# Rotation of the tensor engine's software pipeline: prologue, loop body, loop bounds and offset registers

A Trainium2 kernel in raw Bass, reviewed for correctness before it was run.

## The reference

~~~python
import numpy as np
import jax
import jax.numpy as jnp
def _softmax(x, axis=-1):
    return jax.nn.softmax(x, axis=axis)
def _gelu(x):
    return jax.nn.gelu(x, approximate=True)
def _silu(x):
    return jax.nn.silu(x)
def _sigmoid(x):
    return jax.nn.sigmoid(x)
def _layernorm(x, axis=-1, eps=1e-05):
    m = jnp.mean(x, axis=axis, keepdims=True)
    v = jnp.var(x, axis=axis, keepdims=True)
    return (x - m) / jnp.sqrt(v + eps)
def _scatter_add(tgt, idx, src, axis=0):
    return tgt.at[idx].add(src)
def _segment_sum(src, seg, n):
    return jax.ops.segment_sum(src, seg, n)
kernel_name = 'mk_cond_seq_d1_seqx_r4_b6d1be'
def setup_inputs(seed: int=0):
    np.random.seed(seed)
    _w = jnp.asarray
    def _rec_inputs():
        import jax
        import jax.numpy as jnp
        _rk = jax.random.key(seed)
        x = -1.528e-05 + 0.9999 * jax.random.normal(jax.random.fold_in(_rk, 1), (64, 64, 512), jnp.float32)
        _lenS = 64 - jax.random.randint(jax.random.fold_in(_rk, 7), (64,), 0, max(1, 64 // 4) + 1, jnp.int32)
        _lenS2 = 64 - jax.random.randint(jax.random.fold_in(_rk, 8), (64,), 0, max(1, 64 // 4) + 1, jnp.int32)
        itok_B_1_2 = jax.random.randint(jax.random.fold_in(_rk, 11), (64,), 1, 3, jnp.int32)
        return (x, itok_B_1_2)
    x, itok_B_1_2 = _rec_inputs()
    def _L0_cond_setup():
        import jax, jax.numpy as jnp
        import numpy as np
        B, S, H = (8, 512, 512)
        BN = 256
        E = 3
        LN_EPS = 1e-05
        key = jax.random.key(seed)
        ks = jax.random.split(key, 8)
        stream = jax.random.randint(ks[0], (B,), 0, E, dtype=jnp.int32)
        hidden_states = jax.random.normal(ks[1], (B, S, H), dtype=jnp.float32)
        W_down = jax.random.normal(ks[2], (E, H, BN), dtype=jnp.float32) * 0.02
        b_down = jnp.zeros((E, BN), dtype=jnp.float32)
        W_up = jax.random.normal(ks[3], (E, BN, H), dtype=jnp.float32) * 0.02
        b_up = jnp.zeros((E, H), dtype=jnp.float32)
        ln_w = jnp.ones((E, H), dtype=jnp.float32)
        ln_b = jnp.zeros((E, H), dtype=jnp.float32)
        return {'stream': stream, 'hidden_states': hidden_states, 'W_down': W_down, 'b_down': b_down, 'W_up': W_up, 'b_up': b_up, 'ln_w': ln_w, 'ln_b': ln_b}
    _L0_cond_all = _L0_cond_setup()
    _L0_cond_in = {k: v for k, v in _L0_cond_all.items() if k in ('W_down', 'b_down', 'W_up', 'b_up', 'ln_w', 'ln_b')}
    del _L0_cond_all
    return {'x': x, 'itok_B_1_2': itok_B_1_2, 'L0_cond_W_down': _L0_cond_in['W_down'], 'L0_cond_b_down': _L0_cond_in['b_down'], 'L0_cond_W_up': _L0_cond_in['W_up'], 'L0_cond_b_up': _L0_cond_in['b_up'], 'L0_cond_ln_w': _L0_cond_in['ln_w'], 'L0_cond_ln_b': _L0_cond_in['ln_b']}
def reference(x, itok_B_1_2, L0_cond_W_down, L0_cond_b_down, L0_cond_W_up, L0_cond_b_up, L0_cond_ln_w, L0_cond_ln_b):
    import jax
    import jax.numpy as jnp
    def _L0_cond_ref(stream, hidden_states, W_down, b_down, W_up, b_up, ln_w, ln_b):
        import jax, jax.numpy as jnp
        import numpy as np
        B, S, H = (8, 512, 512)
        BN = 256
        E = 3
        LN_EPS = 1e-05
        Wd = W_down[stream]
        bd = b_down[stream]
        Wu = W_up[stream]
        bu = b_up[stream]
        g = ln_w[stream]
        b = ln_b[stream]
        residual = hidden_states
        h = jnp.einsum('bsh,bhk->bsk', hidden_states, Wd) + bd[:, None, :]
        h = jax.nn.gelu(h, approximate=False)
        h = jnp.einsum('bsk,bkh->bsh', h, Wu) + bu[:, None, :]
        h = residual + h
        mean = jnp.mean(h, axis=-1, keepdims=True)
        var = jnp.mean(jnp.square(h - mean), axis=-1, keepdims=True)
        h = (h - mean) * jax.lax.rsqrt(var + LN_EPS)
        return h * g[:, None, :] + b[:, None, :]
    x = _L0_cond_ref(itok_B_1_2, x, L0_cond_W_down, L0_cond_b_down, L0_cond_W_up, L0_cond_b_up, L0_cond_ln_w, L0_cond_ln_b)
    return x
_drawn_inputs = setup_inputs
def setup_inputs(seed=0):
    import zlib
    import numpy as np
    out = dict(_drawn_inputs(seed))
    spreads = {'L0_cond_b_down': (0.0, 0.413),
     'L0_cond_b_up': (0.0, 0.1),
     'L0_cond_ln_w': (1.0, 0.2),
     'L0_cond_ln_b': (0.0, 0.1)}
    factors = {}
    for name, (base, spread) in spreads.items():
        noise = np.random.default_rng([zlib.crc32(name.encode()), seed]).standard_normal(out[name].shape)
        drawn = base * np.exp(spread * noise) if base else spread * noise
        out[name] = jnp.asarray(drawn.astype(out[name].dtype))
    for name, factor in factors.items():
        out[name] = (out[name] * factor).astype(out[name].dtype)
    return out
~~~

## The kernel before

This version passed the check below.

~~~python
from contextlib import ExitStack
import numpy as np
import concourse.bass as bass
from concourse import mybir
P = 128
F32 = mybir.dt.float32
F32R = mybir.dt.float32r
I32 = mybir.dt.int32
ALU = mybir.AluOpType
ACT = mybir.ActivationFunctionType
SEQS, SEQ, H = 64, 64, 512
E, BN = 3, 256
EPS = 1e-5
PER_TILE = P // SEQ
TILES = SEQS // PER_TILE + (E - 1) // 2
SLOTS = TILES * PER_TILE
HC, BC = H // P, BN // P
RING = 4
DUMP = SEQS
OUT_SEQS = SEQS + E + 1
C_SLOT = 0
C_STEP = C_SLOT + SLOTS
C_BEFORE = C_STEP + E + 1
C_ONES = C_BEFORE + SEQS
C_SEQ = C_ONES + SEQS
C_DUMP = C_SEQ + 1
C_ALL = C_DUMP + SLOTS
T_LOAD = 0
T_STORE = SLOTS
T_OFF = 2 * SLOTS + 1
T_ALL = T_OFF + TILES + 2
def constants():
    c = np.zeros((SEQS, C_ALL), np.float32)
    c[:, C_SLOT:C_SLOT + SLOTS] = np.arange(SLOTS)
    c[:, C_STEP:C_STEP + E + 1] = [-1e30, *range(1, E), 1e30]
    c[:, C_BEFORE:C_BEFORE + SEQS] = np.triu(np.ones((SEQS, SEQS)), 1)
    c[:, C_ONES:C_ONES + SEQS] = 1
    c[:, C_SEQ] = np.arange(SEQS)
    c[:, C_DUMP:C_DUMP + SLOTS] = DUMP + E * (1 - np.arange(SLOTS) % 2)
    return c
def steps(eng, registers, step, first, last, loop):
    for t in range(first, RING * loop[0]):
        step(t, t % RING, t // RING, registers(t, 1), 0)
    with eng.Fori(loop[0], loop[1]) as r:
        regs = registers(r * RING, RING)
        for k in range(RING):
            step(r * RING + k, k, r, regs, k)
    for t in range(RING * loop[1], last + 1):
        step(t, t % RING, t // RING, registers(t, 1), 0)
def held(t, low=0, high=10**9):
    return not isinstance(t, int) or low <= t <= high
def build(nc, x, stream, w_down, b_down, w_up, b_up, ln_w, ln_b, const, identity, out):
    with ExitStack() as ctx:
        def sb(name, shape, dt=F32):
            return ctx.enter_context(nc.sbuf_tensor(name, shape, dt))
        def ps(name):
            return ctx.enter_context(nc.psum_tensor(name, [P, 512], F32))
        def sem(name):
            return ctx.enter_context(nc.semaphore(name))
        cst = sb("cst", [SEQS, C_ALL])
        ident = sb("ident", [P, P])
        wd_raw = sb("wd_raw", [P, E, HC, BN])
        wu_raw = sb("wu_raw", [P, E, BC, H])
        wd = sb("wd", [P, HC, E, 2 * BN], F32R)
        wu_hi = sb("wu_hi", [P, BC, E, H], F32R)
        wu_lo = sb("wu_lo", [P, BC, E, H], F32R)
        bd_all = sb("bd_all", [P, E, H])
        bu_all = sb("bu_all", [P, E * H])
        lnw_all = sb("lnw_all", [P, E * H])
        lnb_all = sb("lnb_all", [P, E * H])
        xs = [sb(f"x{k}", [P, H]) for k in range(RING)]
        xT_hi = [sb(f"xT_hi{k}", [P, H], F32R) for k in range(2)]
        xT_lo = [sb(f"xT_lo{k}", [P, H], F32R) for k in range(2)]
        xb = [sb(f"xb{k}", [P, H]) for k in range(RING)]
        g = [sb(f"g{k}", [P, BN]) for k in range(2)]
        gT_hi = [sb(f"gT_hi{k}", [P, BN], F32R) for k in range(2)]
        gT_lo = [sb(f"gT_lo{k}", [P, BN], F32R) for k in range(2)]
        ys = [sb(f"y{k}", [P, H]) for k in range(RING)]
        res = [sb(f"res{k}", [P, H]) for k in range(RING)]
        hb = [sb(f"hb{k}", [P, BN]) for k in range(2)]
        row_sum = [sb(f"row_sum{k}", [P, 1]) for k in range(RING)]
        minus_mean = [sb(f"minus_mean{k}", [P, 1]) for k in range(RING)]
        square = sb("square", [P, H])
        square_sum = [sb(f"square_sum{k}", [P, 1]) for k in range(RING)]
        warm = sb("warm", [P, 1])
        var_eps = [sb(f"var_eps{k}", [P, 1]) for k in range(RING)]
        rstd = [sb(f"rstd{k}", [P, 1]) for k in range(RING)]
        shift = [sb(f"shift{k}", [P, 1]) for k in range(RING)]
        minus_half = sb("minus_half", [P, 1])
        s_idx = sb("s_idx", [SEQS, 1], I32)
        s_wrap = sb("s_wrap", [SEQS, 1], I32)
        s_ge = sb("s_ge", [SEQS, E + 1])
        s_hot = sb("s_hot", [SEQS, E])
        s_up_i = sb("s_up_i", [SEQS, E], I32)
        s_pad_i = sb("s_pad_i", [SEQS, E], I32)
        s_prod = sb("s_prod", [SEQS, 2 * E])
        s_pos = sb("s_pos", [SEQS, 2])
        s_place = sb("s_place", [SEQS, SLOTS])
        s_row = sb("s_row", [1, 3, SLOTS])
        table = sb("table", [1, T_ALL], I32)
        xT_ps = [ps(f"xT_ps{k}") for k in range(2)]
        h_ps = [ps(f"h_ps{k}") for k in range(2)]
        gT_ps = [ps(f"gT_ps{k}") for k in range(2)]
        y_ps = [ps(f"y_ps{k}") for k in range(2)]
        rank_ps, slot_ps = h_ps[0], h_ps[1]
        stream_in = sem("stream_in")
        const_in = sem("const_in")
        ident_in = sem("ident_in")
        wd_in = [sem(f"wd_in{e}") for e in range(E)]
        wu_in = [sem(f"wu_in{e}") for e in range(E)]
        bd_in = sem("bd_in")
        bu_in = sem("bu_in")
        ln_in = sem("ln_in")
        x_in = [sem(f"x_in{k}") for k in range(RING)]
        stored = [sem(f"stored{k}") for k in range(RING)]
        sorting = sem("sorting")
        ranked = sem("ranked")
        loads_ready = sem("loads_ready")
        offsets_ready = sem("offsets_ready")
        stores_ready = sem("stores_ready")
        wd_hi_ready = sem("wd_hi_ready")
        wd_lo_ready = sem("wd_lo_ready")
        wu_hi_ready = sem("wu_hi_ready")
        wu_lo_ready = sem("wu_lo_ready")
        wu_lo_ready_pool = sem("wu_lo_ready_pool")
        wd_lo_ready_pool = sem("wd_lo_ready_pool")
        warmed = sem("warmed")
        half_ready = sem("half_ready")
        xT_ready = sem("xT_ready")
        xT_hi_ready = sem("xT_hi_ready")
        xT_lo_ready = sem("xT_lo_ready")
        h_ready = sem("h_ready")
        g_ready = sem("g_ready")
        gT_ready = sem("gT_ready")
        gT_hi_ready = sem("gT_hi_ready")
        gT_lo_ready = sem("gT_lo_ready")
        y_ready = sem("y_ready")
        xb_ready = sem("xb_ready")
        sum_ready = sem("sum_ready")
        hb_ready = sem("hb_ready")
        mean_ready = sem("mean_ready")
        squares_ready = sem("squares_ready")
        eps_added = sem("eps_added")
        rstd_ready = sem("rstd_ready")
        shift_ready = sem("shift_ready")
        norm_ready = sem("norm_ready")
        scaled = sem("scaled")
        scaled_dve = sem("scaled_dve")
        res_ready_dve = sem("res_ready_dve")
        res_ready = sem("res_ready")
        block = ctx.enter_context(nc.Block())
        def entries(eng, column, n, high):
            _, regs = nc.values_load_multi_w_load_instructions(
                table[0:1, bass.ds(column, n)], engines=[eng.engine], min_val=0, max_val=high,
                skip_runtime_bounds_check_because="the table's entries come from clamped experts and their ranks")
            return regs
        def offsets(eng, t, n):
            return entries(eng, t + T_OFF, n, (E - 1) * H)
        def to_all(w):
            return w.rearrange("(a e) n -> a (e n)", a=1).to_broadcast([P, w.shape[0] * w.shape[1]])
        def wait_result(eng, t):
            if isinstance(t, int) and t > LAST_POOL:
                eng.wait_ge(res_ready_dve, t - LAST_POOL)
            else:
                eng.wait_ge(res_ready, t + 1)
        LAST_POOL = TILES - 5
        LAG = 6
        def store(eng, t, k, s, seq):
            src = xb if isinstance(t, int) and t > LAST_POOL else res
            eng.dma_start(out[bass.ds(seq, 1)].rearrange("a s h -> (a s) h"),
                          src[k][s * SEQ:(s + 1) * SEQ, :]).then_inc(stored[k], 16)
        @block.sync
        def _(sp):
            sp.dma_start(s_idx[:], stream.rearrange("(b a) -> b a", a=1)).then_inc(stream_in, 16)
            for e in range(E):
                sp.dma_start(wd_raw[:, e],
                             w_down[e].rearrange("(c p) n -> p c n", p=P)).then_inc(wd_in[e], 16)
            sp.wait_ge(loads_ready, 1)
            def load(k, seqs):
                for s in range(PER_TILE):
                    sp.dma_start(xs[k][s * SEQ:(s + 1) * SEQ, :],
                                 x[bass.ds(seqs[s], 1)].rearrange("a s h -> (a s) h")).then_inc(x_in[k], 16)
            first = entries(sp, T_LOAD, RING * PER_TILE, SEQS - 1)
            load(0, first[0 * PER_TILE:])
            sp.dma_start(bd_all[:, :, 0:BN], to_all(b_down).rearrange("p (e n) -> p e n", e=E)).then_inc(bd_in, 16)
            for e in range(E):
                sp.dma_start(wu_raw[:, e],
                             w_up[e].rearrange("(c p) n -> p c n", p=P)).then_inc(wu_in[e], 16)
            load(1, first[1 * PER_TILE:])
            sp.dma_start(bu_all[:], to_all(b_up)).then_inc(bu_in, 16)
            load(2, first[2 * PER_TILE:])
            sp.dma_start(lnw_all[:], to_all(ln_w)).then_inc(ln_in, 16)
            sp.dma_start(lnb_all[:], to_all(ln_b)).then_inc(ln_in, 16)
            load(3, first[3 * PER_TILE:])
            sp.wait_ge(stores_ready, 1)
            def registers(t, n):
                loads = stores = None
                if held(t, 0, TILES - 1 - RING):
                    loads = entries(sp, (t + RING) * PER_TILE + T_LOAD, n * PER_TILE, SEQS - 1)
                if held(t, LAG, TILES - 1 + LAG):
                    stores = entries(sp, t - LAG + T_STORE, n, OUT_SEQS - 1)
                return loads, stores
            def step(t, k, r, regs, i):
                loads, stores = regs
                if held(t, 0, TILES - 1 - RING):
                    sp.wait_ge(xT_ready, t + 1)
                    sp.wait_ge(xb_ready, t + 1)
                    load(k, loads[i * PER_TILE:])
                if held(t, LAG, TILES - 1 + LAG):
                    wait_result(sp, t - LAG)
                    store(sp, t - LAG, (k - LAG) % RING, 0, stores[i])
            steps(sp, registers, step, 0, TILES - 1 + LAG, (2, (TILES - RING) // RING))
            for k in range(RING):
                sp.wait_ge(stored[k], 16 * PER_TILE * len(range(k, TILES, RING)))
        @block.tensor
        def _(pe):
            pe.wait_ge(const_in, 16)
            pe.wait_ge(sorting, SORT_HOT)
            pe.matmul(rank_ps[0:SEQS, 0:E], cst[:, C_BEFORE:C_BEFORE + SEQS], s_hot[:],
                      start=True, stop=True)
            pe.matmul(rank_ps[0:SEQS, E:2 * E], cst[:, C_ONES:C_ONES + SEQS], s_hot[:],
                      start=True, stop=True).then_inc(ranked, 1)
            pe.wait_ge(sorting, SORT_PLACE)
            for row, values in enumerate(((cst[:, C_SEQ:C_SEQ + 1],), (s_ge[:, 1:2], s_ge[:, 2:3]),
                                          (cst[:, C_ONES:C_ONES + 1],))):
                for n, v in enumerate(values):
                    last = pe.matmul(slot_ps[0:1, row * SLOTS:(row + 1) * SLOTS], v, s_place[:],
                                     start=(n == 0), stop=(n == len(values) - 1))
            last.then_inc(ranked, 1)
            pe.wait_ge(ident_in, 16)
            def transpose_x(t, k, r):
                pe.wait_ge(x_in[k], (r + 1) * (16 * PER_TILE))
                if held(t, 2):
                    pe.wait_ge(xT_lo_ready, t - 1)
                for c in range(HC):
                    last = pe.transpose(xT_ps[k % 2][:, c * P:(c + 1) * P], xs[k][:, c * P:(c + 1) * P], ident[:])
                last.then_inc(xT_ready, 1)
            def wd_of(c, part, off):
                return wd[:, c].rearrange("p e n -> p (e n)")[:, bass.ds(off + part * BN, BN)]
            def wu_of(w, c, off):
                return w[:, c].rearrange("p e n -> p (e n)")[:, bass.ds(off, H)]
            def down(t, k, off):
                hi, lo, acc = xT_hi[k % 2], xT_lo[k % 2], h_ps[k % 2][:, 0:BN]
                pe.wait_ge(xT_hi_ready, t + 1)
                for c in range(HC):
                    pe.matmul(acc, hi[:, c * P:(c + 1) * P], wd_of(c, 0, off), start=(c == 0), stop=False)
                    pe.matmul(acc, hi[:, c * P:(c + 1) * P], wd_of(c, 1, off), start=False, stop=False)
                pe.wait_ge(xT_lo_ready, t + 1)
                for c in range(HC):
                    last = pe.matmul(acc, lo[:, c * P:(c + 1) * P], wd_of(c, 0, off), start=False,
                                     stop=(c == HC - 1))
                last.then_inc(h_ready, 1)
            def transpose_g(t, k):
                pe.wait_ge(g_ready, t + 1)
                for c in range(BC):
                    last = pe.transpose(gT_ps[k % 2][:, c * P:(c + 1) * P], g[k % 2][:, c * P:(c + 1) * P], ident[:])
                last.then_inc(gT_ready, 1)
            def up(t, k, off):
                hi, lo, acc = gT_hi[k % 2], gT_lo[k % 2], y_ps[k % 2][:]
                pe.wait_ge(gT_hi_ready, t + 1)
                if held(t, 2):
                    pe.wait_ge(sum_ready, t - 1)
                for c in range(BC):
                    pe.matmul(acc, hi[:, c * P:(c + 1) * P], wu_of(wu_hi, c, off), start=(c == 0), stop=False)
                    pe.matmul(acc, hi[:, c * P:(c + 1) * P], wu_of(wu_lo, c, off), start=False, stop=False)
                pe.wait_ge(gT_lo_ready, t + 1)
                for c in range(BC):
                    last = pe.matmul(acc, lo[:, c * P:(c + 1) * P], wu_of(wu_hi, c, off), start=False,
                                     stop=(c == BC - 1))
                last.then_inc(y_ready, 1)
            transpose_x(0, 0, 0)
            pe.wait_ge(wd_hi_ready, E)
            pe.wait_ge(wd_lo_ready, E - 1)
            pe.wait_ge(wd_lo_ready_pool, 1)
            pe.wait_ge(offsets_ready, 1)
            def registers(t, n):
                return offsets(pe, t - 1, n + 1)
            def step(t, k, r, regs, i):
                if held(t, 0, TILES - 1):
                    down(t, k, regs[i + 1])
                if held(t, 0, TILES - 2):
                    transpose_x(t + 1, (k + 1) % RING, r + (k + 1) // RING)
                if held(t, 1):
                    if isinstance(t, int) and t == 1:
                        pe.wait_ge(wu_hi_ready, E)
                        pe.wait_ge(wu_lo_ready, E - 1)
                        pe.wait_ge(wu_lo_ready_pool, 1)
                    up(t - 1, (k - 1) % RING, regs[i])
                if held(t, 0, TILES - 1):
                    transpose_g(t, k)
            steps(pe, registers, step, 0, TILES, (1, TILES // RING))
        @block.scalar
        def _(act):
            def high(dst, src):
                return act.activation(dst, src, ACT.Copy)
            act.dma_start(cst[:], const).then_inc(const_in, 16)
            act.dma_start(ident[:], identity).then_inc(ident_in, 16)
            act.wait_ge(half_ready, 1)
            act.activation(warm[:], minus_half[:], ACT.Gelu)
            for e in range(E):
                act.wait_ge(wd_in[e], 16)
                high(wd[:, :, e, 0:BN], wd_raw[:, e]).then_inc(wd_hi_ready, 1)
            def split_x(t, k):
                act.wait_ge(xT_ready, t + 1)
                if held(t, 2):
                    act.wait_ge(h_ready, t - 1)
                high(xT_hi[k % 2][:], xT_ps[k % 2][:]).then_inc(xT_hi_ready, 1)
            def gelu(t, k):
                act.wait_ge(hb_ready, t + 1)
                act.activation(g[k % 2][:], hb[k % 2][:], ACT.Gelu).then_inc(g_ready, 1)
            def split_g(t, k):
                act.wait_ge(gT_ready, t + 1)
                if held(t, 2):
                    act.wait_ge(y_ready, t - 1)
                high(gT_hi[k % 2][:], gT_ps[k % 2][:, 0:BN]).then_inc(gT_hi_ready, 1)
            def variance(t, k):
                act.wait_ge(mean_ready, t + 1)
                if held(t, RING):
                    act.wait_ge(rstd_ready, t - RING + 1)
                act.activation(square[:], ys[k][:], ACT.Square, bias=minus_mean[k][:],
                               accum_out=square_sum[k][:]).then_inc(squares_ready, 1)
                act.wait_ge(squares_ready, t + 1)
                act.activation(var_eps[k][:], square_sum[k][:], ACT.Copy, bias=EPS,
                               scale=1.0 / H).then_inc(eps_added, 1)
            def normalise(t, k, r):
                act.wait_ge(shift_ready, t + 1)
                if held(t, RING):
                    act.wait_ge(stored[k], r * (16 * PER_TILE))
                act.activation(res[k][:], ys[k][:], ACT.Identity, bias=shift[k][:],
                               scale=rstd[k][:]).then_inc(norm_ready, 1)
            split_x(0, 0)
            for e in range(E):
                if e == E - 1:
                    gelu(0, 0)
                act.wait_ge(wu_in[e], 16)
                high(wu_hi[:, :, e], wu_raw[:, e]).then_inc(wu_hi_ready, 1)
            def registers(t, n):
                if held(t, LAG, TILES - 1 + LAG):
                    return entries(act, t - LAG + T_STORE + TILES, n, OUT_SEQS - 1)
            def step(t, k, r, regs, i):
                if held(t, 1, TILES - 1):
                    gelu(t, k)
                if held(t, 0, TILES - 2):
                    split_x(t + 1, (k + 1) % RING)
                if held(t, 2, TILES + 1):
                    variance(t - 2, (k - 2) % RING)
                if held(t, 0, TILES - 1):
                    split_g(t, k)
                if held(t, 4, LAST_POOL + 4):
                    normalise(t - 4, (k - 4) % RING, r + (k - 4) // RING)
                if held(t, LAG, TILES - 1 + LAG):
                    wait_result(act, t - LAG)
                    store(act, t - LAG, (k - LAG) % RING, 1, regs[i])
            steps(act, registers, step, 0, TILES - 1 + LAG, (2, TILES // RING))
        @block.vector
        def _(dve):
            done = [0]
            def then(ins):
                done[0] += 1
                ins.then_inc(sorting, 1)
                dve.wait_ge(sorting, done[0])
            dve.memset(minus_half[:], -0.5).then_inc(half_ready, 1)
            then(dve.memset(table[:], 0))
            dve.wait_ge(stream_in, 16)
            then(dve.tensor_scalar(s_wrap[:], s_idx[:], 0.0, float(E), ALU.is_lt, ALU.mult))
            then(dve.tensor_tensor(s_wrap[:], s_idx[:], s_wrap[:], ALU.add))
            dve.wait_ge(const_in, 16)
            then(dve.tensor_scalar(s_ge[:], cst[:, C_STEP:C_STEP + E + 1], s_wrap[:], None, ALU.is_le))
            then(dve.tensor_tensor(s_hot[:], s_ge[:, 0:E], s_ge[:, 1:E + 1], ALU.subtract))
            assert done[0] == SORT_HOT
            dve.wait_ge(ranked, 1)
            then(dve.tensor_scalar(s_up_i[:], rank_ps[0:SEQS, E:2 * E], float(PER_TILE - 1), None, ALU.add))
            then(dve.tensor_scalar(s_pad_i[:], s_up_i[:], 1, 1, ALU.logical_shift_right, ALU.logical_shift_left))
            then(dve.scalar_tensor_tensor(out=s_prod[:, 0:E], in0=s_hot[:], scalar=1.0, in1=rank_ps[0:SEQS, 0:E],
                                          op0=ALU.mult, op1=ALU.mult, accum_out=s_pos[:, 0:1]))
            then(dve.scalar_tensor_tensor(out=s_prod[:, E:2 * E - 1], in0=s_pad_i[:, 0:E - 1], scalar=1.0,
                                          in1=s_ge[:, 1:E], op0=ALU.mult, op1=ALU.mult,
                                          accum_out=s_pos[:, 1:2]))
            then(dve.tensor_scalar(s_place[:], cst[:, C_SLOT:C_SLOT + SLOTS], s_pos[:, 0:1], s_pos[:, 1:2],
                                   ALU.subtract, ALU.is_equal))
            assert done[0] == SORT_PLACE
            dve.wait_ge(ranked, 2)
            seq, expert, taken = (slot_ps[0:1, j * SLOTS:(j + 1) * SLOTS] for j in range(3))
            first = expert.rearrange("a (t s) -> a t s", s=PER_TILE)[:, :, 0]
            dve.tensor_copy(table[0:1, T_LOAD:T_LOAD + SLOTS], seq).then_inc(loads_ready, 1)
            dve.tensor_scalar(table[0:1, T_OFF:T_OFF + TILES], first, float(H), None,
                              ALU.mult).then_inc(offsets_ready, 1)
            row1 = s_row[:, 1, :].rearrange("a (t s) -> a t s", s=PER_TILE)
            dump = cst[0:1, C_DUMP:C_DUMP + SLOTS].rearrange("a (t s) -> a t s", s=PER_TILE)
            for s in range(PER_TILE):
                dve.tensor_tensor(row1[:, :, s], dump[:, :, s], first, ALU.add)
            then(dve.tensor_scalar(s_row[:, 0, :], taken, -1.0, 1.0, ALU.mult, ALU.add))
            then(dve.tensor_tensor(s_row[:, 2, :], s_row[:, 1, :], s_row[:, 0, :], ALU.mult))
            dve.tensor_tensor(table[0:1, T_STORE:T_STORE + SLOTS].rearrange("a (s t) -> a t s", s=PER_TILE),
                              s_row[:, 2, :].rearrange("a (t s) -> a t s", s=PER_TILE),
                              seq.rearrange("a (t s) -> a t s", s=PER_TILE), ALU.add).then_inc(stores_ready, 1)
            def low(dst, whole, high):
                return dve.tensor_tensor(dst, whole, high, ALU.subtract)
            for e in range(1, E):
                dve.wait_ge(wd_hi_ready, e + 1)
                low(wd[:, :, e, BN:2 * BN], wd_raw[:, e], wd[:, :, e, 0:BN].bitcast(F32)).then_inc(wd_lo_ready, 1)
            def split_x(t, k):
                dve.wait_ge(xT_hi_ready, t + 1)
                low(xT_lo[k % 2][:], xT_ps[k % 2][:], xT_hi[k % 2][:].bitcast(F32)).then_inc(xT_lo_ready, 1)
            def split_g(t, k):
                dve.wait_ge(gT_hi_ready, t + 1)
                low(gT_lo[k % 2][:], gT_ps[k % 2][:, 0:BN], gT_hi[k % 2][:].bitcast(F32)).then_inc(gT_lo_ready, 1)
            def centre(t, k):
                off = offsets(dve, t, 1)[0]
                dve.wait_ge(ln_in, 32)
                dve.wait_ge(mean_ready, t + 1)
                dve.scalar_tensor_tensor(out=xb[k][:], in0=ys[k][:], scalar=minus_mean[k][:],
                                         in1=lnw_all[:, bass.ds(off, H)], op0=ALU.add,
                                         op1=ALU.mult).then_inc(scaled_dve, 1)
            def finish(t, k):
                off = offsets(dve, t, 1)[0]
                dve.wait_ge(scaled_dve, t - LAST_POOL)
                dve.wait_ge(rstd_ready, t + 1)
                dve.scalar_tensor_tensor(out=xb[k][:], in0=xb[k][:], scalar=rstd[k][:],
                                         in1=lnb_all[:, bass.ds(off, H)], op0=ALU.mult,
                                         op1=ALU.add).then_inc(res_ready_dve, 1)
            def add_bias(t, k, r, off):
                dve.wait_ge(x_in[k], (r + 1) * (16 * PER_TILE))
                dve.tensor_tensor(xb[k][:], xs[k][:], bu_all[:, bass.ds(off, H)], ALU.add).then_inc(xb_ready, 1)
            def residual(t, k):
                dve.wait_ge(y_ready, t + 1)
                dve.wait_ge(xb_ready, t + 1)
                if held(t, RING):
                    dve.wait_ge(norm_ready, t - RING + 1)
                dve.scalar_tensor_tensor(out=ys[k][:], in0=y_ps[k % 2][:], scalar=1.0, in1=xb[k][:],
                                         op0=ALU.mult, op1=ALU.add, accum_out=row_sum[k][:]).then_inc(sum_ready, 1)
            def mean(t, k):
                dve.wait_ge(sum_ready, t + 1)
                dve.tensor_scalar(minus_mean[k][:], row_sum[k][:], -1.0 / H, None, ALU.mult).then_inc(mean_ready, 1)
            def shifts(t, k):
                dve.wait_ge(rstd_ready, t + 1)
                dve.tensor_scalar(shift[k][:], minus_mean[k][:], rstd[k][:], None, ALU.mult).then_inc(shift_ready, 1)
            def down_bias(t, k, off):
                dve.wait_ge(h_ready, t + 1)
                dve.tensor_tensor(hb[k % 2][:], h_ps[k % 2][:, 0:BN], bd_rows[:, bass.ds(off, BN)],
                                  ALU.add).then_inc(hb_ready, 1)
            bd_rows = bd_all[:].rearrange("p e n -> p (e n)")
            split_x(0, 0)
            dve.wait_ge(bd_in, 16)
            down_bias(0, 0, offsets(dve, 0, 1)[0])
            for e in range(1, E):
                dve.wait_ge(wu_hi_ready, e + 1)
                low(wu_lo[:, :, e], wu_raw[:, e], wu_hi[:, :, e].bitcast(F32)).then_inc(wu_lo_ready, 1)
            def registers(t, n):
                return offsets(dve, t, n + 1) if held(t, 0, TILES - 1) else None
            def step(t, k, r, regs, i):
                if held(t, 0, TILES - 2):
                    split_x(t + 1, (k + 1) % RING)
                if held(t, 1, TILES):
                    residual(t - 1, (k - 1) % RING)
                if held(t, 0, TILES - 1):
                    split_g(t, k)
                if held(t, 1, TILES):
                    mean(t - 1, (k - 1) % RING)
                if held(t, 0, TILES - 2):
                    down_bias(t + 1, (k + 1) % RING, regs[i + 1])
                if isinstance(t, int) and t == 0:
                    dve.wait_ge(bu_in, 16)
                    add_bias(0, 0, 0, regs[0])
                if held(t, 0, TILES - 2):
                    add_bias(t + 1, (k + 1) % RING, r + (k + 1) // RING, regs[i + 1])
                if held(t, 3, LAST_POOL + 3):
                    shifts(t - 3, (k - 3) % RING)
                if isinstance(t, int) and t > LAST_POOL + 2 and t < TILES:
                    centre(t - 2, (k - 2) % RING)
                if isinstance(t, int) and t == TILES - 1:
                    for u in range(LAST_POOL + 1, TILES - 2):
                        finish(u, u % RING)
            steps(dve, registers, step, 0, TILES, (2, TILES // RING - 1))
            for t in range(TILES - 2, TILES):
                centre(t, t % RING)
                finish(t, t % RING)
        @block.gpsimd
        def _(pool):
            def low(dst, whole, high):
                return pool.tensor_tensor(dst, whole, high, ALU.subtract)
            pool.wait_ge(wd_hi_ready, 1)
            low(wd[:, :, 0, BN:2 * BN], wd_raw[:, 0], wd[:, :, 0, 0:BN].bitcast(F32)).then_inc(wd_lo_ready_pool, 1)
            pool.wait_ge(wu_hi_ready, 1)
            low(wu_lo[:, :, 0], wu_raw[:, 0], wu_hi[:, :, 0].bitcast(F32)).then_inc(wu_lo_ready_pool, 1)
            pool.wait_ge(half_ready, 1)
            pool.wait_ge(offsets_ready, 1)
            pool.wait_ge(ln_in, 32)
            def inverse_std(t, k):
                pool.wait_ge(eps_added, t + 1)
                if held(t, RING):
                    pool.wait_ge(norm_ready, t - RING + 1)
                pool.tensor_tensor(rstd[k][:], var_eps[k][:], minus_half[:], ALU.pow).then_inc(rstd_ready, 1)
            def scale(t, k, off):
                pool.wait_ge(norm_ready, t + 1)
                pool.tensor_tensor(res[k][:], res[k][:], lnw_all[:, bass.ds(off, H)], ALU.mult).then_inc(scaled, 1)
            def offset(t, k, off):
                pool.wait_ge(scaled, t + 1)
                pool.tensor_tensor(res[k][:], res[k][:], lnb_all[:, bass.ds(off, H)], ALU.add).then_inc(res_ready, 1)
            def registers(t, n):
                return offsets(pool, t - 2, n) if held(t, 2, LAST_POOL + 2) else None
            def step(t, k, r, regs, i):
                if held(t, 0, TILES - 1):
                    inverse_std(t, k)
                if isinstance(t, int) and t == LAST_POOL + 3:
                    offset(t - 3, (k - 3) % RING, offsets(pool, t - 3, 1)[0])
                if held(t, 2, LAST_POOL + 2):
                    scale(t - 2, (k - 2) % RING, regs[i])
                if held(t, 2, LAST_POOL + 1):
                    offset(t - 2, (k - 2) % RING, regs[i])
            steps(pool, registers, step, 0, TILES - 1, (1, (LAST_POOL + 2) // RING))
SORT_HOT, SORT_PLACE = 5, 10
_INS = ["x", "itok_B_1_2", "L0_cond_W_down", "L0_cond_b_down", "L0_cond_W_up", "L0_cond_b_up",
        "L0_cond_ln_w", "L0_cond_ln_b"]
def kernel(**inputs):
    import concourse.bacc as bacc
    from concourse.bass_utils import run_bass_kernel_spmd
    nc = bacc.Bacc("TRN2", target_bir_lowering=False, num_devices=1)
    arrays = {name: np.ascontiguousarray(inputs[name]) for name in _INS}
    arrays["constants"] = constants()
    arrays["identity"] = np.eye(P, dtype=np.float32)
    args = [nc.dram_tensor(name, a.shape, mybir.dt.from_np(a.dtype), kind="ExternalInput").ap()
            for name, a in arrays.items()]
    out = nc.dram_tensor("out", (OUT_SEQS, SEQ, H), F32, kind="ExternalOutput").ap()
    build(nc, *args, out)
    r = run_bass_kernel_spmd(nc, [arrays], core_ids=[0])
    return r.results[0]["out"][:SEQS]
~~~

## The change

The change reshapes the TensorE program so that one loop step holds a tile's `transpose_g(t)` and `up(t)`, with `down(t + 1)` and `transpose_x(t + 2)` issued between them. `down(0)` and `transpose_x(1)` move into a prologue ahead of the loop. Offsets are then read from `t` rather than `t - 1`, the step needs fewer edge conditions, and the loop ends at `TILES - 1` instead of running one extra step. All other engine programs stay as they are.

~~~diff
--- before.py
+++ after.py
@@ -272,24 +272,24 @@
             pe.wait_ge(wd_hi_ready, E)
             pe.wait_ge(wd_lo_ready, E - 1)
             pe.wait_ge(wd_lo_ready_pool, 1)
             pe.wait_ge(offsets_ready, 1)
+            down(0, 0, offsets(pe, 0, 1)[0])
+            transpose_x(1, 1, 0)
             def registers(t, n):
-                return offsets(pe, t - 1, n + 1)
+                return offsets(pe, t, n + 1)
             def step(t, k, r, regs, i):
-                if held(t, 0, TILES - 1):
-                    down(t, k, regs[i + 1])
+                transpose_g(t, k)
                 if held(t, 0, TILES - 2):
-                    transpose_x(t + 1, (k + 1) % RING, r + (k + 1) // RING)
-                if held(t, 1):
-                    if isinstance(t, int) and t == 1:
-                        pe.wait_ge(wu_hi_ready, E)
-                        pe.wait_ge(wu_lo_ready, E - 1)
-                        pe.wait_ge(wu_lo_ready_pool, 1)
-                    up(t - 1, (k - 1) % RING, regs[i])
-                if held(t, 0, TILES - 1):
-                    transpose_g(t, k)
-            steps(pe, registers, step, 0, TILES, (1, TILES // RING))
+                    down(t + 1, (k + 1) % RING, regs[i + 1])
+                if held(t, 0, TILES - 3):
+                    transpose_x(t + 2, (k + 2) % RING, r + (k + 2) // RING)
+                if isinstance(t, int) and t == 0:
+                    pe.wait_ge(wu_hi_ready, E)
+                    pe.wait_ge(wu_lo_ready, E - 1)
+                    pe.wait_ge(wu_lo_ready_pool, 1)
+                up(t, k, regs[i])
+            steps(pe, registers, step, 0, TILES - 1, (1, (TILES - 2) // RING))
         @block.scalar
         def _(act):
             def high(dst, src):
                 return act.activation(dst, src, ACT.Copy)
~~~

## The check

The check is the build for the chip, then a run in the instruction-level simulator with its race detector on. The run must end, and the outputs must be finite and agree with the reference within bounds. The ways it can end:

A. it passes
B. a data race: two accesses to the same memory (SBUF, PSUM or DRAM) that nothing orders, a PSUM bank conflict among them
C. a semaphore race: a wait that different increments can meet, or an increment or clear that is not ordered with a wait and can change what the wait sees
D. deadlock or hang: instructions wait on each other for ever, whether the build finds the cycle, the simulator stops, or the run times out
E. NaN or inf turns up in an output or on the way
F. wrong values: finite, but they differ from the reference by more than the check allows
G. a read of memory that was never written or still holds another tile's data, or an access out of bounds
H. the build refuses the kernel: no space, an operand or instruction that the hardware rules do not allow, or a check of the builder such as low-precision accumulation
I. the chip stops the program with an error

## The review, before the run

Only the TensorE block changes, so the question is whether its instruction order, waits, increments or operands differ from the version that passed. Here TILES = 33 and RING = 4.

**Order.** The old program after `transpose_x(0)` runs down 0, Tx 1, Tg 0, down 1, Tx 2, the `wu` waits, up 0, Tg 1, down 2, Tx 3, up 1, and so on. The new prologue gives down 0 and Tx 1. Step 0 then gives Tg 0, down 1, Tx 2, `wu` waits, up 0, and step 1 gives Tg 1, down 2, Tx 3, up 1. The sequences are the same.
- At the end, the old program runs down 32, up 31, Tg 32, up 32. The new step 31 runs Tg 31, down 32, up 31, and step 32 runs Tg 32, up 32. These also match.

**Trip counts.** `steps(..., 0, TILES - 1, (1, (TILES - 2) // RING))` gives Python steps 0–3, a loop with r = 1..6 (t = 4..27), and Python steps 28–32.
- `held` is always true for a symbolic t, so the loop must stay inside every guard. 27 is below both `TILES - 2` = 31 and `TILES - 3` = 30.
- Down covers 0 plus 1..32. Tx covers 0, 1 and 2..32. Tg and up cover 0..32. Each of `xT_ready`, `h_ready`, `gT_ready` and `y_ready` therefore gets 33 increments, as before.

**Ring indices.** `transpose_x(t + 2, (k + 2) % RING, r + (k + 2) // RING)` uses slot 0 or 1 with r + 1 when k is 2 or 3. The `x_in` threshold `(r + 1) * 32` is then right. For t = 2 it waits `xT_lo_ready` ≥ 1, as before. `transpose_x(1, 1, 0)` waits `x_in[1]` ≥ 32 and correctly skips the reuse wait.

**Offsets.** `offsets(pe, t, n + 1)` puts tile t in `regs[i]` and tile t + 1 in `regs[i + 1]`, matching `up(t, k, regs[i])` and `down(t + 1, ..., regs[i + 1])`.
- The last call, t = 32 and n = 1, reads columns 165 and 166 of a 168-column table. Column 166 holds zero from `dve.memset(table[:], 0)`. PE is ordered after that by `pe.wait_ge(sorting, SORT_PLACE)`.
- In the loop the widest read is columns 157..161.
- The prologue's `offsets(pe, 0, 1)[0]` follows `pe.wait_ge(offsets_ready, 1)`, and DVE already uses the same one-entry form.
- The loop still loads five registers per trip with the same live ranges. Apart from the `x_in` thresholds, the symbolic wait values are t+1, t+2 and t−1, which make seven distinct values over four steps, as many as before.

**PSUM reuse without direct waits.** This is the place that deserves the least trust, because `down` has no wait of its own for the reader of its bank.
- `h_ps`: down(t + 1) follows Tg(t), which waits `g_ready` ≥ t + 1. That implies `hb_ready` for tile t, so DVE has finished `down_bias(t - 1)` on the same bank.
- `slot_ps` is `h_ps[1]`: down(1) follows Tg(0). Its `g_ready` comes through `down_bias(0)`, which DVE issues after all its reads of `slot_ps`. `rank_ps` reads end before `SORT_PLACE`.
- `gT_ps`: Tg(t) follows up(t − 1), which waits `gT_lo_ready` ≥ t. Both readers of tile t − 2 are therefore done.
- `xT_ps`: Tx(t + 2) waits `xT_lo_ready` ≥ t + 1, and that subtract follows ScalarE's copy.
- `y_ps`: up(t) waits `sum_ready` ≥ t − 1 once t ≥ 2.
- Each accumulation group opens and closes inside one call, so none spans a loop edge.

**Split tiles.** ScalarE's `split_x` waits `h_ready`, and its `split_g` waits `y_ready`. Increment order on both is unchanged.

**Deadlock.** The `wu` waits moved from t == 1 to t == 0 but still stand between Tx 2 and up 0. ScalarE's wu copies need `gelu(0, 0)`, which needs only down 0. With the same PE order as the passing version, no new cycle appears.

**Numerics.** The matmuls, operands and accumulation order are identical, and no uninitialised bytes are newly read. What remains is build risk from a longer unrolled tail, five steps against two. Other engines already have tails as long or longer.

Chances: A 95%, B 1%, C 0.5%, D 1%, E 0.25%, F 0.75%, G 0.5%, H 0.75%, I 0.25%.

Forecast: A

## The result

The version passed the check.

## Why

The change passed because it re-cuts the same TensorE sequence of matmuls, transposes and waits at a different point; only the offset-register loads and the loop edges move. Written out, both versions issue down 0, Tx 1, Tg 0, down 1, Tx 2, the `wu` waits and up 0. From there both repeat Tg, down, Tx and up until Tg 32, up 32. The version before passed the same check with the other four engine programs as they stand, so the new risk lies in bounds, indices, register offsets and the guard tied to one step number.

**Loop bound.** `held` is true for every symbolic tile number, so the loop must stay inside the guards by itself. With TILES = 33, `(1, (TILES - 2) // RING)` gives r = 1..6, so t = 4..27. The last two-ahead transpose in the loop is Tx 29. Had the old `TILES // RING` stayed, r = 7 would reach t = 31 and issue Tx 33. That call waits for `x_in[1]` ≥ 288, but slot 1 receives only eight tiles, 256 in all. TensorE would hang there (not run).

**Ring round.** `r + (k + 2) // RING` carries the round for k = 2 and k = 3. With `(k + 1) // RING` left in place, k = 2 would wait one round too low. Tx 4 would then accept `x_in[0]` ≥ 32, which tile 0 already met, and could read `xs[0]` before its new load landed (not run).

**Offsets.** `return offsets(pe, t, n + 1)` moves together with `regs[i + 1]` for down and `regs[i]` for up. With base `t - 1` kept, up 0 would take pad column 132, which holds zero, and so use expert 0. The drawn experts are only 1 and 2, so tile 0 would be wrong (not run). The last read, columns 165 and 166, lies inside 168 columns, and the memset covers column 166.

**`h_ps` reuse.** down(t + 1) overwrites the bank that `down_bias(t - 1)` reads. Tg(t) stands before it and waits `g_ready` ≥ t + 1, which implies `hb_ready` ≥ t + 1. There is a second path. `down` waits `xT_hi_ready` ≥ t + 2, and ScalarE issues that copy after gelu(t), which has itself waited for `hb_ready`.

**Other banks.** `gT_ps` is covered by the `gT_lo_ready` wait in up(t − 1). `xT_ps` and `y_ps` are covered by the `xT_lo_ready` and `sum_ready` waits inside their own calls, whose tile numbers are unchanged.

**Weight waits.** The guard became `t == 0` because up 0 now sits in step 0. A guard left at `t == 1` would put up 0 ahead of all three waits. The ScalarE and VectorE parts would still be finished, because down 1 needs split halves that those engines produce after their `wu` work. GpSimd's low half of expert 0 would have no order (not run).

**Not settled.** No speed is shown for either version. The inputs draw experts 1 and 2 only, so no kept output row depends on expert 0's weights. Other input draws are not shown.

## On a chip

Every PSUM bank that passes between engines here is handed over by semaphores, but a simulator pass does not show chip timing. The Trainium skill's page "PSUM — Partial Sum Buffer" says a collision there raises an error and can corrupt data instead of stalling. No chip run of either version is shown.

## The review in hindsight

The forecast was right. The deciding step was writing out both instruction sequences, "The sequences are the same", and then counting the loop trips with the remark that `held` is always true for a symbolic t. Together these reduce the question to indices and offsets, which the review worked out with numbers.

The place it trusted least was safer than it said. It leaned on "down(t + 1) follows Tg(t)" alone for `h_ps`. `down` also waits on `xT_hi_ready`, and ScalarE produces that copy only after the gelu of the tile before, so a second chain protects the bank. It also wrote that ScalarE's `wu` copies need `gelu(0, 0)`, whereas only the last of the three follows it. Neither point touches the outcome.

It did not mention that the drawn experts never include 0, which limits what a pass proves about expert 0's weight waits.

## What to carry to other kernels

When a software pipeline is rotated, write out the old and new instruction order of that engine, prologue and tail included. If they match, go on to check at least the waits and increments on each instruction, loop bounds, ring slots and rounds, register bases, and guards tied to one step number. A match carries over any fault the old order had. Where guards do not apply to symbolic trip numbers, compute the last trip of the loop and compare each two-ahead wait with the total increments that will ever arrive.
